# A change to a kernel

A Trainium2 kernel in raw Bass for eight cores. Each change is traced through the code before it is run; then its result is given, and at the end why.

## The inputs

From the reference program:

~~~python
kernel_name = 'mk_decoder_postln_d2_seqx_r8_bf7d46'
~~~

The reference program's inputs, by name, type and shape, before any split over the cores:

~~~text
x: float32 [32, 128, 128]
ctx_1024: float32 [32, 128, 128]
fside_BxSx4_0: float32 [32, 128, 4]
L0_attn_Wq: float32 [128, 128]
L0_attn_bq: float32 [128]
L0_attn_Wk: float32 [32, 128]
L0_attn_bk: float32 [32]
L0_attn_Wv: float32 [32, 128]
L0_attn_bv: float32 [32]
L0_attn_Wo: float32 [128, 128]
L0_attn_bo: float32 [128]
L0_xattn_Wq: float32 [128, 1024]
L0_xattn_Wk: float32 [128, 1024]
L0_xattn_Wv: float32 [128, 1024]
L0_xattn_Wo: float32 [1024, 128]
L0_ffn_switch_w: float32 [128, 8]
L0_ffn_switch_b: float32 [8]
L0_ffn_w1: float32 [8, 128, 512]
L0_ffn_b1: float32 [8, 512]
L0_ffn_w2: float32 [8, 512, 128]
L0_ffn_b2: float32 [8, 128]
L1_attn_w_qkv: float32 [3072, 128]
L1_attn_w_out: float32 [128, 1024]
L1_attn_b_out: float32 [128]
L1_xattn_Wq: float32 [1024, 128]
L1_xattn_bq: float32 [1024]
L1_xattn_Wk: float32 [1024, 128]
L1_xattn_bk: float32 [1024]
L1_xattn_Wv: float32 [1024, 128]
L1_xattn_bv: float32 [1024]
L1_xattn_Wo: float32 [128, 1024]
L1_xattn_bo: float32 [128]
L1_xattn_Wg: float32 [16, 8]
L1_xattn_bg: float32 [16]
L1_ffn_router_w: float32 [128, 8]
L1_ffn_router_b: float32 [8]
L1_ffn_w1: float32 [8, 128, 512]
L1_ffn_b1: float32 [8, 512]
L1_ffn_w2: float32 [8, 512, 128]
L1_ffn_b2: float32 [8, 128]
~~~

## The kernel

This version passes the check below. Parts that the changes do not touch are left out, as marked.

~~~python
from contextlib import ExitStack
import numpy as np
import concourse.bass as bass
from concourse import mybir
F32 = mybir.dt.float32
BF16 = mybir.dt.bfloat16
F32R = mybir.dt.float32r
I32 = mybir.dt.int32
NO_SIGN = 0x7FFFFFFF
ALU = mybir.AluOpType
ACT = mybir.ActivationFunctionType
AX = mybir.AxisListType
NCORES = 8
NB = 32 // NCORES
S = 128
# ... lines 16 to 20 left out
F = 512
FC = F // 128
# ... lines 23 to 34 left out
DIFFERENCE_AT = ((8, 1), (8, 2))
ANGLE_AT = (((8, 3), (9, 0), (9, 1)), ((9, 2), (9, 3), (10, 0)))
BOUND_AT, SINE_AT = ((10, 1), (10, 2)), (11, 3)
SCHEDULE = (
    (("rope", -1),),
    (("rope", 0),),
    (("rope", 1),),
    (("rope", 2),),
    (("rope", 3), ("cross0", -1)),
    (("rope", 4), ("cross0", 0), ("geometry", 4)),
    (("rope", 5), ("cross0", 1), ("geometry", 5), ("split0", 0)),
    (("rope", 6), ("cross0", 2), ("geometry", 6), ("split0", 1)),
    (("cross0", 3), ("experts0", -1)),
    (("experts0", 0), ("cross0", 4), ("split0", 2), ("split0", 3), ("geometry", 8)),
    (("experts0", 1), ("cross0", 5), ("levels", -2), ("values0", 0), ("geometry", 9)),
    (("experts0", 2), ("levels", -1), ("cross1", -3), ("geometry", 10)),
    (("experts0", 3), ("geometry", 11), ("levels", 0)),
    (("levels", 1), ("cross1", -2)),
    (("levels", 2),),
    (("levels", 3), ("values1", 0), ("cross1", -1)),
    (("cross1", 0), ("levels", 4), ("split1", 0)),
    (("cross1", 1), ("split1", 1)),
    (("cross1", 2), ("split1", 2)),
    (("cross1", 3), ("experts1", -1), ("split1", 3)),
    (("cross1", 4), ("experts1", 0)),
    (("cross1", 5), ("experts1", 1)),
    (("experts1", 2),),
    (("experts1", 3),),
)
class Core:
    def __init__(self, nc, stack, dram):
        self.nc, self.stack, self.dram = nc, stack, dram
        self.sems = {}
        self.freed = {}
        self.started = self.sem("constants_set")
        self.stored = self.sem("outputs_stored")
        self.bank = [stack.enter_context(nc.psum_tensor(f"bank{i}", [128, 512], F32)) for i in range(8)]
        self.x_all = self.sb("x_all", [128, NB * D])
        self.xT_all = self.sb("xT_all", [128, NB * S])
        self.cT_all = self.sb("cT_all", [128, NB * S])
        self.logits_all = self.sb("logits_all", [128, NB * E])
        self.ident = self.sb("ident", [128, 128])
        self.half_power = self.sb("half_power", [128, HB])
        self.eps_tile = self.sb("eps_tile", [128, HB])
        self.zeros = self.sb("zeros", [128, 1])
        self.quarter_turn = self.sb("quarter_turn", [128, 1])
        self.half = self.sb("half", [128, 1])
        self.dve_mark = self.sb("dve_mark", [128, 1])
        self.att_wo = self.sb("att_wo", [128, H * 64 // 128, D])
        self.att_w = [self.sb(f"att_w{n}", [128, H * 64]) for n in "qk"]
        with ExitStack() as first:
            self.att_w.append(self.sb("att_wv", [128, H * 64], stack=first))
            self.late_mem = self.sb("late_mem", [128, 4 * H * 64], stack=first)
        self.wv_low = [self.sb("wv_low0", [128, H * 64], F32R)]
        self.sb("late_wqk_place", [128, 2 * H * 64])
        self.wv_low.append(self.sb("wv_low1", [128, H * 64], F32R))
        self.sb("late_wo_place", [128, H * 64])
        self.wv_high = self.sb("wv_high", [128, H * 64], F32R)
        self.late_w = [self.late_mem[:, i * H * 64:(i + 1) * H * 64] for i in range(3)]
        self.late_wo = self.late_mem[:, 3 * H * 64:4 * H * 64].rearrange("p (c n) -> p c n", n=D)
        self.qT_mem = self.sb("qT_mem", [128, 2, 8 * 192])
        self.kT_mem = self.sb("kT_mem", [128, 2, 8 * 224])
        self.val_mem = self.sb("val_mem", [128, 2, H * 68])
        self.probs_mem = self.sb("probs_mem", [128, G, HG * S])
        self.ctx_mem = self.sb("ctx_mem", [128, 2, H, 64])
        self.ctxT_mem = self.sb("ctxT_mem", [128, 8, S])
        self.s_x = self.sem("x_loaded")
        self.s_ctx = self.sem("context_loaded")
        self.att_loaded = self.sem("att_weights_loaded")
        self.lev_loaded = self.sem("lev_weights_loaded")
        self.late_loaded = self.sem("late_weights_loaded")
        self.s_wv = [self.sem("wv_loaded0"), self.sem("wv_loaded1")]
        self.s_wvh = self.sem("wv_high_ready")
        self.s_wvl = self.sem("wv_low_ready")
    def sb(self, name, shape, dt=F32, stack=None):
        return (stack or self.stack).enter_context(self.nc.sbuf_tensor(name, shape, dt))
    def sem(self, name):
        if name not in self.sems:
            self.sems[name] = self.nc.alloc_semaphore(name)
        return self.sems[name]
# ... lines 115 to 120 stand in the diff
def value_weights(core, layer, old_read=()):
    raw = (core.att_w[2][:, :], core.late_w[2])[layer]
    def scalar(act):
        def quarter(k, g):
            if g == 2 * (1 - layer):
                act.wait_ge(core.s_wv[layer], 16)
                for read in old_read:
                    act.wait_ge(*read)
                act.activation(core.wv_high[:, :], raw, ACT.Copy).then_inc(core.s_wvh, 1)
        return quarter
    def gpsimd(pool):
        def quarter(k, g):
            if g == 2 * (1 - layer):
                pool.wait_ge(core.s_wvh, layer + 1)
                pool.tensor_tensor(core.wv_low[layer][:, :], raw, core.wv_high[:, :].bitcast(F32), ALU.subtract)\
                    .then_inc(core.s_wvl, 1)
        return quarter
    return Phase(scalar=scalar, gpsimd=gpsimd)
def three_products(pe, out, left, right):
    (lh, ll), (rh, rl) = left, right
    pe.matmul(out, lh, rh, start=True, stop=False)
    pe.matmul(out, ll, rh, start=False, stop=False)
    return pe.matmul(out, lh, rl, start=False, stop=True)
def claim(engine, before, *banks):
    freed, rank = before
    for bank in banks:
        users = [r for r in range(rank) if bank in freed.get(r, ())]
        if users:
            engine.wait_ge(*freed[users[-1]][bank])
def broadcast_rows(ap, n):
    return bass.AP(tensor=ap.tensor, offset=ap.offset, ap=[[0, n]] + [list(p) for p in ap.ap])
class Geometry:
    NJ = 8
    PB = NB // 2
    K = 64
    W = NJ * S
    ANGLE_STEPS = 5 * PB
    def __init__(self, core, emb):
        NJ, PB, W = self.NJ, self.PB, self.W
        self.core, self.dram, self.emb = core, core.dram, emb
        used = 0
        def part(n):
            nonlocal used
            used += n
            return core.late_mem[:, used - n:used]
        self.pos = part(PB * W)
        BOXES = 2 * PB * (S + NJ)
        self.boxes = part(BOXES)
        used -= BOXES
        self.lo, self.hi, self.lo_j, self.hi_j = part(PB * S), part(PB * S), part(PB * NJ), part(PB * NJ)
        self.size, self.size_j = part(PB * S), part(PB * NJ)
        self.quarter_turn = core.quarter_turn
        self.sines, self.cosines = self.pos, core.late_mem[:, PB * W:2 * PB * W]
        self.turns = self.cosines[:, (PB - 1) * W:PB * W]
        self.s_in = core.sem("geo_boxes_loaded")
        self.s_pre = core.sem("geo_prepared")
        self.s_inv = core.sem("geo_sizes_inverted")
        self.s_dist = core.sem("geo_distance_step")
        self.s_floor = core.sem("geo_floor_step")
        self.s_log = core.sem("geo_logs_ready")
        self.s_diff = core.sem("geo_difference_ready")
        self.s_ang = core.sem("geo_angle_step")
        self.s_abs = core.sem("geo_abs_ready")
        self.s_feat = core.sem("geo_features_ready")
        self.s_out = core.sem("geo_stored")
    def load(self, sp):
        sp.dma_start(self.boxes, self.dram["boxes_wide"]).then_inc(self.s_in, 16)
    def store(self, sp):
        for trig, t in enumerate((self.sines, self.cosines)):
            sp.wait_ge(self.s_feat, trig + 1)
            sp.dma_start(self.emb[:, trig, :, :].rearrange("q p w -> p q w"),
                         t.rearrange("p (q w) -> p q w", q=self.PB)).then_inc(self.s_out, 16)
    def pair(self, t, q):
        return t[:, q * self.W:(q + 1) * self.W]
    def by_pairs(self, t, q, r0, r1):
        return self.pair(t, q)[r0:r1].rearrange("p (n m) -> p n m", n=self.NJ)
    def grid(self, t, q, r0, r1):
        return t[r0:r1, q * S:(q + 1) * S].rearrange("p (a n) -> p a n", a=1).broadcast_to([r1 - r0, self.NJ, S])
    def columns(self, t, q, r0, r1):
        return t[r0:r1, q * self.NJ:(q + 1) * self.NJ].rearrange("p (n a) -> p n a", a=1)\
# ... lines 201 to 220 left out
    def vector(self, v):
# ... lines 222 to 240 left out
        def angle(q, part):
# ... lines 242 to 248 left out
            elif part == 1:
# ... lines 250 to 265 left out
        def quarter(k, g):
# ... lines 267 to 269 left out
            for q in range(self.PB):
                if (k, g) == DISTANCE_AT[q]:
                    distance(q)
                elif (k, g) == FLOOR_AT[q]:
                    floor(q)
                elif (k, g) == DIFFERENCE_AT[q]:
                    difference(q)
                elif (k, g) in ANGLE_AT[q]:
                    angle(q, ANGLE_AT[q].index((k, g)))
                elif (k, g) == BOUND_AT[q]:
                    bound(q)
        return quarter
    def scalar(self, act):
# ... lines 283 to 289 left out
        def quarter(k, g):
            if (k, g) == LOG_AT:
                logs()
            elif (k, g) == SINE_AT:
# ... lines 294 to 300 left out
class Tail:
    def __init__(self, core, st, name, bank, bias=None, router=None, x_ready=None, b0=0, done=0):
        self.core, self.bank, self.bias, self.router, self.x_ready = core, bank, bias, router, x_ready
        self.b0, self.done = b0, done
        self.steps = 3 + (bias is not None)
        sb = lambda n, shape: core.sb(f"{name}{b0}_{n}", shape, stack=st)
# ... lines 307 to 311 left out
        sem = lambda n: core.sem(f"{name}_{n}")
# ... lines 313 to 326 left out
    def residual(self, v, b):
# ... lines 328 to 332 left out
        v.tensor_tensor(self.res[:, :], self.bank[:, 0:D], self.tokens(self.core.x_all, b), ALU.add)\
# ... lines 334 to 352 left out
    def turn_x(self, pe, b, bank):
        pe.wait_ge(self.xn_ready, b + 1)
        pe.transpose(bank, self.tokens(self.core.x_all, b), self.core.ident[:, :]).then_inc(self.x_turned, 1)
    def move_xT(self, act, b, bank):
        act.wait_ge(self.x_turned, b + 1)
        act.activation(self.tokens(self.core.xT_all, b), bank, ACT.Copy).then_inc(self.x_moved, 1)
    def route(self, pe, b):
        pe.wait_ge(self.x_moved, b + 1)
        pe.matmul(self.bank[:, S:S + E], self.tokens(self.core.xT_all, b), self.router[0], start=True, stop=True)\
            .then_inc(self.logits_ready, 1)
    def move_logits(self, v, b):
        v.wait_ge(self.logits_ready, b + 1)
        lb = b % NB
        v.tensor_tensor(self.core.logits_all[:, lb * E:(lb + 1) * E], self.bank[:, S:S + E], self.router[1],
# ... lines 367 to 373 left out
def rope_phase(core, st, scratch):
# ... lines 375 to 378 left out
    bank_s, bank_p, bank_o, bank_j = core.bank[0:2], core.bank[2], core.bank[3], core.bank[4:6]
    bank_b, bank_t = core.bank[6], core.bank[7]
# ... lines 381 to 423 left out
    core.take_banks(0, bank0=(s_shift, G * NB), bank1=(s_shift, G * NB), bank2=(s_pT, G * NB), bank3=(s_raw, NB),
                    bank4=(s_mov[0], 2 * NB), bank5=(s_mov[1], NB), bank6=(s_cTm, NB), bank7=(tail.x_moved, NB))
    FIRST_LOADS = 3
    def load(sp):
        sp.dma_start(core.xT_all[:, :], dram["xT"]).then_inc(s_w, 16)
        sp.dma_start(first[:, :], dram["a0_first"]).then_inc(s_w, 16)
        sp.dma_start(core.ident[:, :], dram["identity"]).then_inc(s_w, 16)
# ... lines 431 to 433 left out
    def tensor(pe):
        def project(b, part):
# ... lines 436 to 440 left out
            if part == 2:
# ... lines 442 to 444 left out
                for r in range(4):
                    mm = pe.transpose(bank_j[1][:, r * S:(r + 1) * S],
                                      qpad[:, 4 * r:4 * r + 4, :].rearrange("p h d -> p (h d)"), core.ident[:, :])
                mm.then_inc(s_prj[1], 1)
                pe.wait_ge(s_mov[0], 2 * b + 1)
                pe.transpose(bank_j[0][:, 0:S], kpad[:, :, :].rearrange("p h d -> p (h d)"),
                             core.ident[:, :]).then_inc(s_prj[0], 1)
        def scores(b, i):
# ... lines 453 to 457 left out
            pe.matmul(bank_s[i % 2][:, :], qT[:, par, i, :], kT[:, par, :, :].rearrange("p g n -> p (g n)"),
                      start=True, stop=True).then_inc(s_scores, 1)
        def turn_probs(b, i):
# ... lines 461 to 464 left out
            for g in range(G):
                mm = pe.transpose(bank_p[:, g * S:(g + 1) * S], probs[:, i, g, :], core.ident[:, :])
# ... lines 467 to 476 left out
        def turn_back(b):
# ... lines 478 to 480 left out
            for i in range(HG):
                mm = pe.transpose(bank_b[:, i * S:(i + 1) * S], raw[:, i, :], core.ident[:, :])
            mm.then_inc(s_back, 1)
        def turn_context(b):
            pe.wait_ge(s_norm, b + 1)
            pe.transpose(bank_b[:, 0:S], ctx[:, b % 2, :, :].rearrange("p h d -> p (h d)"),
                         core.ident[:, :]).then_inc(s_cT, 1)
# ... lines 488 to 495 left out
        def warm(n):
            zero = kT[:, 1, :, :].rearrange("p g n -> p (g n)").bitcast(BF16)
            for _ in range(n):
                pe.matmul(bank_o[:, :], zero[:, 0:128], zero[:, 0:512], start=True, stop=True)
        def quarter(k, g):
# ... lines 501 to 524 left out
            elif g < 2 and 0 <= k - 1 < NB:
# ... lines 526 to 531 left out
    def vector(v):
# ... lines 533 to 557 left out
        def shift(b, g):
            t = G * b + g
            sc = bank_s[g % 2][:, :].rearrange("p (h n) -> p h n", h=HG)
# ... lines 561 to 601 left out
    def scalar(act):
# ... lines 603 to 612 left out
        def move_probs(b, i):
# ... lines 614 to 616 left out
            act.activation(probsT[:, :, i, :], bank_p[:, :].rearrange("p (g n) -> p g n", g=G), ACT.Copy)\
# ... lines 618 to 634 left out
        def quarter(k, g):
# ... lines 636 to 650 left out
            elif g < 2 and 0 <= k - 1 < NB:
# ... lines 652 to 665 left out
def cross_phase(core, st, layer, x_before, xT_before, router, emb=None, scratch=None, rest_free=None):
    dram = core.dram
    boxes = layer == 1
# ... lines 669 to 672 left out
    sb = lambda n, shape, dt=F32: core.sb(f"cross{layer}_{n}", shape, dt, stack=st)
    sem = lambda n: core.sem(f"cross_{n}")
    bank_s, bank_p, bank_t = core.bank[0:2], core.bank[2], core.bank[6]
    bank_o = core.bank[7 if boxes else 3]
    bank_g = [core.bank[5], core.bank[3]]
# ... lines 678 to 733 left out
    before = core.take_banks(
        1 + 3 * layer, bank0=(s_exp, G * BEND), bank1=(s_exp, G * BEND), bank2=(s_pT, G * BEND),
        bank4=(s_mov[1 if boxes else 0], FILLS * BEND), bank6=(tail.logits_moved, BEND),
        **(dict(bank7=(s_cTm, 2 * BEND), bank5=(s_gated, G * NB), bank3=(s_gated, G * NB)) if boxes
           else dict(bank3=(s_cTm, 2 * BEND), bank5=(s_mov[1], FILLS * BEND))))
    def bank_j(b, k):
        return core.bank[5 if k == 1 and (not boxes or b == B0) else 4]
# ... lines 741 to 760 left out
    def tensor(pe):
        def fill(k, b, n):
            if boxes and b > B0 and k == 1:
                pe.wait_ge(s_mov[0], FILLS * b + n + 1)
            elif boxes and b > B0 and (b, n) != (B0 + 1, 0):
                pe.wait_ge(s_mov[1], FILLS * b + n)
            elif b > 0 or n > 0:
                pe.wait_ge(s_mov[k], FILLS * b + n)
        def project(b, part, banks):
# ... lines 770 to 774 left out
            for k in banks:
# ... lines 776 to 783 left out
                elif boxes:
# ... lines 785 to 792 left out
        def scores(b, g):
# ... lines 794 to 798 left out
            for i in range(HG):
                for odd in range(2):
                    h = head(g + odd, i)
                    c, r = h // 2, HD * (h % 2)
                    mm = pe.matmul(bank_s[odd][:, i * S:(i + 1) * S], qT[r:r + HD, par, c, :],
# ... lines 804 to 811 left out
                    pe.wait_ge(s_mov[1], FILLS * (b + 1))
            if lb > 0 or g > 0:
                pe.wait_ge(s_gated, G * lb + g)
            h0 = 8 * (g // 2)
            for X in range(2):
                pe.matmul(bank_g[X][:, :], ones[:, :], bg_wide[:, h0:h0 + 8, :].rearrange("p h n -> p (h n)"),
                          start=True, stop=False, skip_group_check=True)
                for j in range(4):
                    out = bank_g[X][:, :].rearrange("p (h n) -> p h n", h=8)
                    mm = pe.matmul(out[:, :, 16 * j:16 * j + 16], feats[:, par, 4 * X + j, :],
                                   wbox[:, h0:h0 + 8, :], start=False, stop=(j == 3), skip_group_check=True)
            mm.then_inc(s_box, 1)
        def turn_probs(b, g):
            t = G * b + g
            pe.wait_ge(s_norm, t + 1)
            if t > 0:
                pe.wait_ge(s_pT, t)
            for i in range(HG):
                mm = pe.transpose(bank_p[:, i * S:(i + 1) * S], probs[:, g, i, :], core.ident[:, :])
            mm.then_inc(s_turn, 1)
        def weigh_values(b, half):
            pe.wait_ge(s_pT, G * b + 2 * half + 2)
            if b > 0 or half > 0:
                pe.wait_ge(s_cTm, 2 * b + half)
            if half == 0:
                for k in range(2):
                    pe.wait_ge(s_mov[k], FILLS * (b + 1))
            for cc in range(4):
                for odd in range(2):
                    h = 8 * half + 2 * cc + odd
                    mm = pe.matmul(bank_o[HD * odd:HD * odd + HD, cc * S:(cc + 1) * S], val[:, b % 2, h, :],
                                   probsT[:, h, :], start=True, stop=True)
            mm.then_inc(s_ctx, 1)
        def project_out(b):
            pe.wait_ge(s_cTm, 2 * (b + 1))
            if b > B0:
                tail.bank_free(pe, b - 1)
            elif boxes:
                pe.wait_ge(s_bias, 3)
            for c in range(CH):
                mm = pe.matmul(bank_t[:, 0:D], ctxT[:, c, :], wo[:, c, :], start=(c == 0), stop=(c == CH - 1))
            mm.then_inc(tail.out_ready, 1)
        def turn_x(b):
            pe.wait_ge(tail.res_step, tail.before(b) + 1)
            tail.turn_x(pe, b, bank_t[:, 0:S])
        def fold_value_bias():
            pe.wait_ge(s_bias, 1)
            for c in range(CH):
                mm = pe.matmul(bank_t[:, 3 * D:4 * D], bv_wide[:, c, :], wo[:, c, :], start=(c == 0),
                               stop=(c == CH - 1))
            mm.then_inc(s_bias, 1)
        def quarter(k, g):
            b = B0 + k
            now, last, older = 0 <= k < NB, 0 <= k - 1 < NB, k >= 2
            if k <= -2:
                return
            if k == -1:
                if g == 0:
                    pe.wait_ge(s_w, 16 * len(wl))
                    pe.wait_ge(core.s_ctx, 16)
                    pe.wait_ge(*w_loaded)
                    if boxes:
                        pe.wait_ge(s_bg, 10)
                    claim(pe, before, 4, 5)
                project(B0, g, (0, 1))
                return
            if k == 0:
                claim(pe, before, *((0, 1), (5, 3) if boxes else (), (2,), ())[g])
            if k == 1:
                claim(pe, before, *((7 if boxes else 3,), (6,), (), ())[g])
                if boxes and g == 1:
                    fold_value_bias()
            if now and g % 2 == 0:
                scores(b, g)
            if now and boxes and g % 2 == 1:
                box_weights(b, g - 1)
            if k + 1 < NB and boxes and g > 0:
                project(b + 1, g - 1, (1,))
            if last and g % 2 == 0:
# ... lines 891 to 896 stand in the diff
                turn_probs(b - 1, g + 2)
# ... lines 898 to 903 stand in the diff
        return quarter
    def vector(v):
        def empty(b, part):
            if part == 3:
                return
            par = b % 2
            v.wait_ge(s_prj[1], FILLS * b + part + 1)
            if part == 2:
                v.tensor_copy(val[:, par, 8:16, 0:HD], bank_j(b, 1)[:, :].rearrange("p (h d) -> p h d", d=HD))\
                    .then_inc(s_mov[1], 1)
                return
            dst = (qT, kT)[part][:, par, 4:8, :]
            if boxes:
                bb = (bq, bk)[part][:, 4:8].rearrange("p (c a) -> p c a", a=1).broadcast_to([128, 4, S])
                v.scalar_tensor_tensor(out=dst, in0=bank_j(b, 1)[:, :].rearrange("p (c n) -> p c n", c=4),
                                       scalar=(SCALE, 1.0)[part], in1=bb, op0=ALU.mult, op1=ALU.add)\
                    .then_inc(s_mov[1], 1)
            else:
                v.tensor_scalar(dst.rearrange("p c n -> p (c n)"), bank_j(b, 1)[:, :], (SCALE, 1.0)[part], None,
                                ALU.mult).then_inc(s_mov[1], 1)
        def gate(b, g):
            lb = b - B0
            v.wait_ge(s_exp, G * b + g + 1)
            if g % 2 == 0:
                v.wait_ge(s_box, 2 * lb + g // 2 + 1)
            for X in range(2):
                p = probs[:, g, :, 64 * X:64 * X + 64]
                box = bank_g[X][:, :].rearrange("p (h n) -> p h n", h=8)[:, g % 2:8:2, :]
                ins = v.scalar_tensor_tensor(out=p, in0=box, scalar=CLIP, in1=p, op0=ALU.max, op1=ALU.mult)
            ins.then_inc(s_gated, 1)
            v.wait_ge(s_gated, G * lb + g + 1)
            v.tensor_reduce(sums[:, g, :], probs[:, g, :, :], AX.X, ALU.add).then_inc(s_sum, 1)
        def largest(b, g):
            t = G * b + g
            v.wait_ge(s_scores, t + 1)
            if t >= 2:
                v.wait_ge(s_exp, t - 1)
            v.tensor_reduce(top[:, g % 2, :], bank_s[g % 2][:, :].rearrange("p (h n) -> p h n", h=HG), AX.X, ALU.max,
                            negate=True).then_inc(s_top, 1)
        def normalise_probs(b, g):
            t = G * b + g
            if boxes:
                gate(b, g)
                v.wait_ge(s_sum, G * (b - B0) + g + 1)
            else:
                v.wait_ge(s_exp, t + 1)
            v.reciprocal(inv[:, g, :], sums[:, g, :]).then_inc(s_inv, 1)
            v.wait_ge(s_inv, t + 1)
            v.tensor_tensor(probs[:, g, :, :], probs[:, g, :, :], inv[:, g, :].rearrange("p (h a) -> p h a", a=1)
                            .broadcast_to([128, HG, S]), ALU.mult).then_inc(s_norm, 1)
        def move_context(b, half):
            v.wait_ge(s_ctx, 2 * b + half + 1)
            if half == 0 and b > B0:
                v.wait_ge(tail.out_ready, b)
            v.tensor_copy(ctxT[:, 4 * half:4 * half + 4, :].rearrange("p c n -> p (c n)"), bank_o[:, :])\
                .then_inc(s_cTm, 1)
        def split_box_bias():
            v.wait_ge(s_w, 16 * len(wl))
            v.tensor_scalar(bq[:, :], bq[:, :], SCALE, None, ALU.mult).then_inc(s_bq, 1)
            v.memset(ones[:, :], 1.0).then_inc(s_bg, 1)
            v.memset(bg_wide[:, :, :], 0.0).then_inc(s_bg, 1)
            n = 2
            for part in range(3):
                v.tensor_copy(bg_part[:, part, :], bg_rest[:, :]).then_inc(s_bg, 1)
                n += 1
                v.wait_ge(s_bg, n)
                if part < 2:
                    v.tensor_tensor(bg_rest[:, :], bg_rest[:, :], bg_part[:, part, :], ALU.subtract)\
                        .then_inc(s_bg, 1)
                    n += 1
                    v.wait_ge(s_bg, n)
            for part in range(3):
                r = 32 * part
                v.tensor_copy(bg_wide[r:r + 1, :, :], bg_part[r:r + 1, part, :].rearrange("p (h n) -> p h n", n=1)
                              .broadcast_to([1, H, 64])).then_inc(s_bg, 1)
        def quarter(k, g):
            b = B0 + k
            now, last, older = 0 <= k < NB, 0 <= k - 1 < NB, k >= 2
            if k == -3:
                if g == 1:
# ... lines 984 to 998 left out
            def normalise_previous():
                if now and g > 0:
                    normalise_probs(b, g - 1)
                elif last and g == 0:
# ... lines 1003 to 1026 left out
    def scalar(act):
# ... lines 1028 to 1046 left out
        def move_probs(b, g):
# ... lines 1048 to 1051 left out
            act.activation(probsT[:, h0:h0 + 7:2, :], bank_p[:, :].rearrange("p (h n) -> p h n", h=HG), ACT.Copy)\
                .then_inc(s_pT, 1)
        def exponentials(b, g):
# ... lines 1055 to 1058 left out
            for i in range(HG):
                at, minus_top = bank_s[g % 2][:, i * S:(i + 1) * S], top[:, g % 2, i:i + 1]
# ... lines 1061 to 1072 left out
        def quarter(k, g):
# ... lines 1074 to 1093 left out
            elif g < 2 and last:
# ... lines 1095 to 1117 left out
class Experts:
    GATE_STEPS, GATE_EXP = (9, 18), (2, 8)
    def __init__(self, core):
        self.core = core
# ... lines 1122 to 1125 left out
        self.w2 = sb("experts_w2", [128, E, FC, D])
        self.b1 = sb("experts_b1", [128, 2, E, FC])
# ... lines 1128 to 1131 left out
        self.hid = sb("experts_hidden", [128, 2, FC, TB])
# ... lines 1133 to 1157 left out
        self.s_a = sem("activated")
# ... lines 1159 to 1188 left out
                .then_inc(self.s_w2, 16)
    def split(self, layer):
        def scalar(act):
            def quarter(k, g):
                n = E // 2 * layer + k
                if g == 1:
                    act.wait_ge(self.s_w1[n % 2], 16 * (n // 2 + 1))
                    if layer > 0:
                        act.wait_ge(self.s_h, 2 * E * HALVES * layer)
                    act.activation(self.w1h[:, k, :], self.w1[:, n % 2, :], ACT.Copy).then_inc(self.s_w1h, 1)
            return quarter
        def gpsimd(pool):
            def quarter(k, g):
                n = E // 2 * layer + k
                if g == 2:
                    pool.wait_ge(self.s_w1h, n + 1)
                    pool.tensor_tensor(self.w1l[:, k, :], self.w1[:, n % 2, :], self.w1h[:, k, :].bitcast(F32),
                                       ALU.subtract).then_inc(self.s_w1l, 1)
            return quarter
        return Phase(scalar=scalar, gpsimd=gpsimd)
    def layer(self, layer, tail, tail_batches):
        core = self.core
        top2 = layer == 1
        func = ACT.Relu if top2 else ACT.Gelu_apprx_tanh
        bank_h, at_y = core.bank[0:2], (3, 5) if top2 else (7,)
        STEPS = E * HALVES
        before = core.take_banks(2 + 3 * layer, bank0=(self.s_a, FC * STEPS * (layer + 1)),
                                 bank1=(self.s_a, FC * STEPS * (layer + 1)),
                                 **{f"bank{n}": (self.s_acc, STEPS * (layer + 1)) for n in at_y})
        def step_of(k, g):
            tile, e = HALVES * layer + k // 2, 4 * (k % 2) + g
            return tile, e, E * tile + e
        def tokens(t, tile):
            c0 = (tile % HALVES) * TB
            return t[:, c0:c0 + TB]
        def gate_steps(tile):
            return sum(HALVES * n for n in self.GATE_STEPS[:layer]) + (tile % HALVES) * self.GATE_STEPS[layer]
        def hidden_chunk(c):
            return bank_h[c // 2][:, (c % 2) * TB:(c % 2 + 1) * TB]
        def y_half(i):
            return core.bank[at_y[i % len(at_y)]][:, (i % 2) * TB:(i % 2 + 1) * TB]
        def tensor(pe):
            def hidden(tile, e, i):
                pe.wait_ge(self.s_w1l, E // 2 * layer + e // 2 + 1)
                if e == 0:
                    pe.wait_ge(self.s_xl, tile + 1)
                xh, xl = self.xh[:, tile % 2, :], self.xl[:, tile % 2, :]
                for half in range(2):
                    if i > 0:
                        pe.wait_ge(self.s_a, FC * (i - 1) + 2 * half + 2)
                    for c in (2 * half, 2 * half + 1):
                        cs = slice((e % 2) * F + c * 128, (e % 2) * F + (c + 1) * 128)
                        wh, wl = self.w1h[:, e // 2, cs], self.w1l[:, e // 2, cs]
                        pe.matmul(hidden_chunk(c), wh, xh, start=True, stop=False)
                        pe.matmul(hidden_chunk(c), wh, xl, start=False, stop=False)
                        mm = pe.matmul(hidden_chunk(c), wl, xh, start=False, stop=True)
                    mm.then_inc(self.s_h, 1)
            def values(i):
                e = i % E
                pe.wait_ge(self.s_a, FC * (i + 1))
                if i >= len(at_y):
                    pe.wait_ge(self.s_acc, i + 1 - len(at_y))
                for t in range(HB):
                    for c in range(FC):
                        mm = pe.matmul(y_half(i)[:, t * D:(t + 1) * D], self.hid[:, i % 2, c, t * S:(t + 1) * S],
                                       self.w2[:, e, c, :], start=(c == 0), stop=(c == FC - 1))
                mm.then_inc(self.s_y, 1)
            def quarter(k, g):
                tile, e, i = step_of(k, g)
                first, last = i % STEPS == 0, i % STEPS == STEPS - 1
                if k == -1:
                    return
                if first:
                    pe.wait_ge(self.s_small, 16 * 3)
                    pe.wait_ge(self.s_w2, 16 * E * (layer + 1))
                    claim(pe, before, 0, 1)
                hidden(tile, e, i)
                if first:
                    claim(pe, before, *at_y)
# ... lines 1268 to 1273 stand in the diff
            def high(tile):
                act.wait_ge(tail.x_moved, tail_batches + HB * (tile % HALVES + 1))
                act.activation(self.xh[:, tile % 2, :], tokens(core.xT_all, tile), ACT.Copy).then_inc(self.s_xh, 1)
            def exponentials(tile):
                act.wait_ge(self.s_gate, gate_steps(tile) + self.GATE_EXP[layer])
                if top2:
                    act.activation(self.m_e[:, :], self.m_d[:, :], ACT.Exp).then_inc(self.s_gexp, 1)
                else:
                    act.activation(self.t_b[:, :, :], self.t_c[:, :, :], ACT.Exp).then_inc(self.s_gexp, 1)
            def quarter(k, g):
                tile, e, i = step_of(k, g)
                if k == -1:
                    if g == 3:
                        act.wait_ge(self.s_small, 16 * 3)
                        high(tile + 1)
                        exponentials(tile + 1)
                        if not top2:
                            act.preload_act_table(func)
                    return
                if e == 0 and i % STEPS > 0:
                    exponentials(tile)
                    if not top2:
                        act.preload_act_table(func)
                elif e == E - 1 and i % STEPS < STEPS - 1:
                    high(tile + 1)
                for c in range(FC):
                    act.wait_ge(self.s_h, 2 * i + c // 2 + 1)
                    act.activation(self.hid[:, i % 2, c, :], hidden_chunk(c), func,
                                   bias=self.b1[:, layer, e, c:c + 1]).then_inc(self.s_a, 1)
                if e == E - 1 and i % STEPS < STEPS - 1 and not top2:
                    act.preload_act_table(ACT.Exp)
            return quarter
        def vector(v):
            def low(tile):
                v.wait_ge(self.s_xh, tile + 1)
                v.tensor_tensor(self.xl[:, tile % 2, :], tokens(core.xT_all, tile),
                                self.xh[:, tile % 2, :].bitcast(F32), ALU.subtract).then_inc(self.s_xl, 1)
            def choose(tile, part):
                n = gate_steps(tile)
                if part == 1:
                    n += 8 if top2 else 6
                lb = HB * (tile % HALVES)
                t_a, t_b, t_c = self.t_a, self.t_b, self.t_c
                m_a, m_b, m_c, m_d, m_e = self.m_a, self.m_b, self.m_c, self.m_d, self.m_e
                gates = self.gates[:, tile % 2, :, :]
                lg = core.logits_all[:, lb * E:(lb + HB) * E].rearrange("p (b e) -> p b e", e=E)
                rank = self.order[:, :].rearrange("p (a e) -> p a e", a=1).broadcast_to([128, HB, E])
                def step(ins):
                    nonlocal n
                    n += 1
                    ins.then_inc(self.s_gate, 1)
                def did(ins):
                    step(ins)
                    v.wait_ge(self.s_gate, n)
                def wide(t):
                    return t[:, :].rearrange("p (b a) -> p b a", a=1).broadcast_to([128, HB, E])
                def first_of_largest(source, top, pick):
                    did(v.tensor_tensor(pick, source, wide(top), ALU.is_equal))
                    did(v.tensor_tensor(t_a[:, :, :], pick, rank, ALU.mult))
                    did(v.tensor_reduce(m_b[:, :], t_a[:, :, :], AX.X, ALU.max))
                    did(v.tensor_tensor(pick, t_a[:, :, :], wide(m_b), ALU.is_equal))
                if part == 0:
                    v.wait_ge(tail.logits_moved, tail_batches + HB * (tile % HALVES + 1))
                    did(v.tensor_reduce(m_a[:, :], lg, AX.X, ALU.max))
                    if not top2:
                        step(v.tensor_tensor(t_c[:, :, :], lg, wide(m_a), ALU.subtract))
                    first_of_largest(lg, m_a, gates)
                    if top2:
                        did(v.scalar_tensor_tensor(out=t_b[:, :, :], in0=gates, scalar=NEG, in1=lg, op0=ALU.mult,
                                                   op1=ALU.add))
                        did(v.tensor_reduce(m_c[:, :], t_b[:, :, :], AX.X, ALU.max))
                        step(v.tensor_tensor(m_d[:, :], m_c[:, :], m_a[:, :], ALU.subtract))
                elif not top2:
                    v.wait_ge(self.s_gexp, tile + 1)
                    did(v.tensor_reduce(m_c[:, :], t_b[:, :, :], AX.X, ALU.add))
                    did(v.reciprocal(m_c[:, :], m_c[:, :]))
                    did(v.tensor_tensor(gates, gates, wide(m_c), ALU.mult))
                else:
                    first_of_largest(t_b[:, :, :], m_c, t_c[:, :, :])
                    v.wait_ge(self.s_gexp, tile + 1)
# ... lines 1354 to 1397 left out
            def quarter(k, g):
# ... lines 1399 to 1418 left out
                elif e == E - 1:
# ... lines 1420 to 1439 left out
def levels_phase(core, st, x_before):
# ... lines 1441 to 1448 left out
    bank_s, bank_j, bank_x = core.bank[2:4], core.bank[4:6], core.bank[6]
    bank_o, bank_t = core.bank[0:2], core.bank[7]
# ... lines 1451 to 1500 left out
    before = core.take_banks(3, bank0=(s_norm, G * NB), bank1=(s_norm, G * NB), bank2=(s_shift, 2 * NB),
                             bank3=(s_shift, 2 * NB), bank4=(s_mov[0], FILLS * NB), bank5=(s_mov[1], FILLS * NB),
                             bank6=(tail.x_moved, NB), bank7=(tail.res_step, tail.before(NB)))
# ... lines 1504 to 1516 left out
    def bank_to_store(copy, par, f):
        bank = bank_j[f % 2]
        h0 = 4 * (f % 2)
        if f < 4:
            return copy((qT, kT)[f // 2][:, par, h0:h0 + 4, COARSE:WIDE], bank[:, :].rearrange("p (c n) -> p c n", c=4))
        return copy(val[:, par, 2 * h0:2 * h0 + 8, 0:HD], bank[:, :].rearrange("p (h d) -> p h d", d=HD))
    def tensor(pe):
        def turn_in(b):
# ... lines 1525 to 1527 left out
            pe.transpose(bank_x[:, (b % 2) * S:(b % 2 + 1) * S], core.x_all[:, b * D:(b + 1) * D],
                         core.ident[:, :]).then_inc(s_in, 1)
# ... lines 1530 to 1537 left out
        def scores(b, X):
# ... lines 1539 to 1543 left out
            for c in range(CH):
                for j in range(4):
                    p = 32 * j
                    pe.matmul(bank_s[X][p:p + 32, 32 * c:32 * c + 32], qT[r:r + 64, par, c, COARSE + p:COARSE + p + 32],
                              kT[r:r + 64, par, c, COARSE + p:COARSE + p + 32], start=True, stop=True)
        def coarse_scores(b, X):
            r, par = 64 * X, b % 2
            pe.wait_ge(s_pool, COARSE_STEPS * (b + 1))
            for c in range(CH):
                q, k = qT[r:r + 64, par, c, :], kT[r:r + 64, par, c, :]
                for j in range(3):
                    p = 32 * j
                    out = bank_s[X][p:p + 32, 256 + 32 * c:288 + 32 * c].rearrange("p (a n) -> p a n", a=2)
# ... lines 1557 to 1593 left out
        def turn_context(b, half):
# ... lines 1595 to 1599 left out
            for c in range(4 * half, 4 * half + 4):
                mm = pe.transpose(bank_t[:, (c % 4) * S:(c % 4 + 1) * S],
                                  ctx[:, b % 2, :, :].rearrange("p h d -> p (h d)")[:, c * 128:(c + 1) * 128],
                                  core.ident[:, :])
            mm.then_inc(s_cT, 1)
        def project_out(b):
            pe.wait_ge(s_cTm, 2 * (b + 1))
            for c in range(CH):
                mm = pe.matmul(bank_t[:, 0:D], ctxT[:, c, :], wo[:, c, :], start=(c == 0), stop=(c == CH - 1))
            mm.then_inc(tail.out_ready, 1)
        def quarter(k, g):
            more = k + 1 < NB
            if k == -2:
                return
            if k == -1:
                if g == 1:
                    pe.wait_ge(s_w, 16 * len(wl))
                    pe.wait_ge(core.lev_loaded, 48)
                    claim(pe, before, 4, 5, 6)
                    turn_in(0)
                    turn_in(1)
                elif g == 2:
                    project(0, 0, 1, 2, 3)
                elif g == 3:
                    project(0, 4, 5)
                return
            if k == NB:
                if g == 0:
                    turn_context(k - 1, 1)
                    turn_x(k - 2)
                elif g == 1:
                    project_out(k - 1)
                elif g == 2:
                    turn_x(k - 1)
                return
            if g == 0:
                if k == 0:
                    claim(pe, before, 2, 3)
                    pe.wait_ge(s_set, SETS)
                    scores(0, 0)
                    coarse_scores(0, 0)
                if k == 1:
                    turn_in(3)
                if more:
                    project(k + 1, 0)
                if k >= 1:
                    if k == 1:
                        claim(pe, before, 7)
                    turn_context(k - 1, 0)
                if more:
                    project(k + 1, 1)
                else:
                    turn_context(k - 1, 1)
            elif g == 1:
                if k == 0:
                    scores(0, 1)
                    coarse_scores(0, 1)
                elif more:
                    turn_context(k - 1, 1)
                if more:
                    project(k + 1, 2)
                if k >= 2:
                    turn_x(k - 2)
                if more:
                    project(k + 1, 3)
                if k >= 1:
                    project_out(k - 1)
            elif g == 2:
                if more:
                    project(k + 1, 4)
                if k > 0:
                    weigh_values(k, 0)
                if k > 0:
                    weigh_values(k, 1)
                if k > 0 and more:
                    scores(k + 1, 0)
            else:
                if k == 0:
                    claim(pe, before, 0, 1)
                    weigh_values(0, 0)
                    scores(1, 0)
                    weigh_values(0, 1)
                if more:
                    project(k + 1, 5)
                if more:
# ... lines 1685 to 1690 stand in the diff
                    scores(k + 1, 1)
# ... lines 1692 to 1697 stand in the diff
        def move_in(b):
            act.wait_ge(s_in, b + 1)
            act.activation(xT_in[:, b % 2, :], bank_x[:, (b % 2) * S:(b % 2 + 1) * S], ACT.Copy).then_inc(s_xe, 1)
        def high(b):
            act.wait_ge(s_xe, b + 1)
            if b > 0:
                for k in range(2):
                    act.wait_ge(s_prj[k], FILLS * b)
            act.activation(x_parts[0][:, :], xT_in[:, b % 2, :], ACT.Copy).then_inc(s_xh, 1)
        def exponentials(b, X):
            act.wait_ge(s_shift, 2 * b + X + 1)
            act.activation(probs[:, X, :, :].rearrange("p h n -> p (h n)"),
                           shifted[:, X, :, :].rearrange("p h n -> p (h n)"), ACT.Exp,
                           scale=float(HD) ** -0.5).then_inc(s_exp, 1)
        def empty(b, *fills):
            if b >= NB:
                return
            for f in fills:
                act.wait_ge(s_prj[f % 2], FILLS * b + f // 2 + 1)
                bank_to_store(lambda o, i: act.activation(o, i, ACT.Copy), b % 2, f).then_inc(s_mov[f % 2], 1)
        def move_context(b, half):
            act.wait_ge(s_cT, 2 * b + half + 1)
            act.activation(ctxT[:, 4 * half:4 * half + 4, :].rearrange("p c n -> p (c n)"), bank_t[:, :], ACT.Copy)\
                .then_inc(s_cTm, 1)
        def quarter(k, g):
            if k == -2:
                return
            if k == -1:
                if g == 1:
                    move_in(0)
                    move_in(1)
                elif g == 2:
                    high(0)
                    empty(0, 0, 1, 2, 3)
                elif g == 3:
                    empty(0, 4, 5)
                return
            if k == NB:
                if g == 0:
                    move_context(k - 1, 1)
                    tail.move_xT(act, k - 2, bank_x[:, 2 * S:3 * S])
                elif g == 2:
                    tail.move_xT(act, k - 1, bank_x[:, 2 * S:3 * S])
                return
            if g == 0:
                if k + 1 < NB:
                    high(k + 1)
                empty(k + 1, 0)
                if k == 1:
                    move_in(3)
                if k >= 1:
                    move_context(k - 1, 0)
                empty(k + 1, 1)
                if k > 0:
                    exponentials(k, 1)
                if k == NB - 1:
                    move_context(k - 1, 1)
            elif g == 1:
                if k == 0:
                    exponentials(0, 0)
                    exponentials(0, 1)
                elif k < NB - 1:
                    move_context(k - 1, 1)
                empty(k + 1, 2)
                if k >= 2:
                    tail.move_xT(act, k - 2, bank_x[:, 2 * S:3 * S])
                empty(k + 1, 3)
            elif g == 2:
                empty(k + 1, 4)
            else:
                empty(k + 1, 5)
                if k == 0:
                    move_in(2)
                if k + 1 < NB:
                    exponentials(k + 1, 0)
                else:
                    move_context(k, 0)
        return quarter
    def vector(v):
        def low(b):
# ... lines 1778 to 1780 left out
        def shift(b, X):
# ... lines 1782 to 1784 left out
            scores = bank_s[X][:, :].rearrange("p (l h n) -> p l h n", l=2, h=8)
# ... lines 1786 to 1831 left out
        def quarter(k, g):
            if k == -2:
                return
            if k == -1:
                if g == 2:
# ... lines 1837 to 1839 left out
                    for X in range(2):
                        v.memset(bank_s[X][96:128, 256:512], 0.0).then_inc(s_set, 1)
# ... lines 1842 to 1845 left out
                elif g == 3:
                    v.wait_ge(s_set, SETS)
                return
            if k == NB:
                if g == 0:
                    tail.normalise(v, k - 2)
                elif g == 1:
                    tail.residual(v, k - 1)
                elif g == 2:
# ... lines 1855 to 1863 left out
            elif g == 1:
# ... lines 1865 to 1871 left out
            elif g == 2:
# ... lines 1873 to 1882 left out
    def gpsimd(pool):
# ... lines 1884 to 1904 left out
        def quarter(k, g):
# ... lines 1906 to 1911 left out
            if k == -1:
                if g == 2:
                    coarse(0, 0)
                elif g == 3:
# ... lines 1916 to 1927 left out
            elif g == 2:
# ... lines 1929 to 1940 left out
def decoder_kernel(nc, dram, out, emb):
    with ExitStack() as stack:
        core = Core(nc, stack, dram)
# ... lines 1944 to 1960 left out
        with nc.Block() as block:
            @block.sync
            def _(sp):
# ... lines 1964 to 2000 left out
            def _(pe):
                run(phases, lambda p: p.tensor, pe)
            @block.scalar
            def _(act):
                run(phases, lambda p: p.scalar, act)
            @block.vector
            def _(v):
                run(phases, lambda p: p.vector, v)
            @block.gpsimd
            def _(pool):
# ... lines 2011 to 2044 left out
def host_arrays(x, ctx_1024, fside_BxSx4_0, **w):
# ... lines 2046 to 2082 left out
    for p, n in (("f0", "L0_ffn_"), ("f1", "L1_ffn_")):
# ... lines 2084 to 2086 left out
        c[p + "_b1"] = a[n + "b1"].reshape(E, FC, 128).transpose(2, 0, 1).reshape(128, E * FC)
# ... lines 2088 to 2095 left out
    for core in range(NCORES):
# ... lines 2097 to 2105 left out
~~~

## The check

Each version is built for the chip and then run in the instruction-level simulator with its race detector on. The run must end, and the outputs must be finite and agree with the reference within bounds. A version can fail by a data race, a semaphore race, a deadlock, NaN or inf, wrong values, a read of memory that it has not written, or a refusal by the build. The simulator fills memory that was never written with NaN and refuses most reads of bytes that still belong to an earlier tile.

## Change 1, to the kernel above

~~~diff
--- before.py
+++ after.py
@@ -115,6 +115,10 @@
     def wait_apart(self, v, sem, value):
         v.wait_ge(sem, value)
         v.tensor_copy(self.dve_mark[:, :], self.eps_tile[:, 0:1])
+    def keep_busy(self, pe, bank, n):
+        halves = self.ident[:, :].bitcast(BF16)
+        for _ in range(n):
+            pe.matmul(bank[:, 0:256], halves[:, 0:128], halves[:, 0:256], start=True, stop=True)
     def take_banks(self, rank, **of):
         self.freed[rank] = {int(name[4:]): told for name, told in of.items()}
         return self.freed, rank
@@ -891,6 +895,8 @@
                 weigh_values(b - 1, g // 2)
             if g == 2 and older:
                 tail.route(pe, b - 2)
+            if boxes and (k, g) == (NB, 1):
+                core.keep_busy(pe, core.bank[4], 12)
             if g >= 2 and now:
                 turn_probs(b, g - 2)
             elif g < 2 and last:
@@ -898,6 +904,10 @@
             if k + 1 < NB:
                 project(b + 1, g, (0,) if boxes else (0, 1))
             if g == 1 and older:
+                if boxes and k == NB:
+                    core.keep_busy(pe, core.bank[4], 7)
+                elif not boxes and k in (NB - 1, NB + 1):
+                    core.keep_busy(pe, core.bank[7] if k == NB - 1 else bank_p, 8)
                 turn_x(b - 2)
             if g == 3 and last:
                 project_out(b - 1)
@@ -1268,6 +1278,9 @@
                 else:
                     values(i - 1)
                 if last:
+                    if not top2:
+                        pe.wait_ge(self.s_a, FC * (i + 1))
+                        core.keep_busy(pe, bank_h[0], 12)
                     values(i)
             return quarter
         def scalar(act):
@@ -1685,6 +1698,8 @@
                     coarse_scores(k + 1, 0)
                 if k == 0:
                     turn_in(2)
+                if not more:
+                    core.keep_busy(pe, bank_s[0], 7)
                 weigh_values(k, 2)
                 weigh_values(k, 3)
                 if more:
@@ -1692,6 +1707,7 @@
                 if more:
                     coarse_scores(k + 1, 1)
                 if not more:
+                    core.keep_busy(pe, bank_s[0], 5)
                     turn_context(k, 0)
         return quarter
     def scalar(act):
~~~

### Trace

1. The hunks in order.
   - A new helper `keep_busy` runs n matmuls into `bank[:, 0:256]`. Both operands are bf16 views of `core.ident`, with `start=True, stop=True`, and no wait or increment.
   - Cross phase, layer 1 only, `(k, g) == (NB, 1)`: 12 matmuls into bank 4.
   - Cross phase at `g == 1 and older`: layer 1 at k=4 puts 7 into bank 4. Layer 0 at k=3 puts 8 into bank 7, and at k=5 puts 8 into `bank_p`, which is bank 2.
   - Experts, layer 0 only, on the last step: a wait on `s_a`, then 12 into `bank_h[0]`, which is bank 0.
   - Levels, k=3, g=3: 7 and then 5 into `bank_s[0]`, which is bank 2.

2. Legality of the operands. `ident` is `[128, 128]` F32, so its bf16 view has 256 columns. `halves[:, 0:128]` and `halves[:, 0:256]` both fit. The output is 256 fp32, or 1 KiB, inside one 2 KiB bank, and the bank is F32. The same kind of bitcast feeds `warm`. `ident` is filled by the DMA of rope's load, and rope's transposes read it on this same queue rows earlier. The halves of 1.0 are 0 and 1.0 in bf16, so nothing is NaN. No group is left open in any target bank: `three_products` and the hidden groups end with `stop=True`.

3. Cross1, bank 4, k=4. The suspicion is whether a fill there may still be unread by ScalarE or VectorE. `bank_j` gives bank 4 to fills of both kinds. The last batch is B0+3, projected by k=2 and 3 (`k + 1 < NB` stops it after k=2). At k=4, g=0, PE runs `weigh_values(b - 1, 0)`, whose `half == 0` branch waits `s_mov[k] >= FILLS * (b + 1)` for both k, with b there being the last batch. So every fill of bank 4 has been copied out before g=1. In the later rows only experts1 runs beside it, with banks 0, 1 and 3, 5. Bank 4 has no later owner, so both hunks of cross1 close.

4. Cross0, k=3, g=1, bank 7. Cross0 never owns this bank: its `take_banks` names 0, 1, 2, 4, 6, 3, 5. Its previous owner is rope, released by `(tail.x_moved, NB)`, i.e. 4. No claim stands in front of the new matmuls. Is PE already behind that release? Rope's last entry is k=6, in the row of cross0 k=2. In the next row at g=0, PE runs `weigh_values(2, 0)`, which waits `s_pT >= 4*2 + 0 + 2 = 10`. The tenth increment is ScalarE's copy of batch 2, g=1, turned by PE at cross0 k=2, g=3 (`g >= 2 and now`). `scores(3, 0)` stands nearby too, needing the fills of batch 3, and those queries use rope's `xT_all`. ScalarE's queue is strict FIFO by the Trainium skill's PSUM page, and rope stands first in the tuple of that row. Rope's `move_xT` for batch 3 thus precedes the copy. The exact quarter of that move, and the waits of `project`, are in left-out lines, but rope ends in that row. VectorE's residual read of bank 7 comes before `xn_ready`, which comes before the turn and the move.

5. Bank 7 afterwards. Experts0 takes it one row later (k=0), first written by `values`, a PE instruction on the same queue. VectorE reads it only after `s_y`. PE matmuls start and complete in program order (same page), and `start=(c == 0)` overwrites the junk.

6. Cross0, k=5, g=1, bank 2. The old contents: the last `turn_probs` is at k=4, g=1. At k=4, g=2, `weigh_values(3, 1)` waits `s_pT >= 12 + 2 + 2 = 16`, all of them. That side closes.

7. The next writer of bank 2 is VectorE, not PE: `v.memset(bank_s[X][96:128, 256:512], 0.0)` at levels k=-1, g=2. A claim against cross0 gives only `s_pT >= 16`, which can be true before the new matmuls run. Can the memset meet them in bank 2? The columns differ, but a PSUM collision goes by bank and quadrant. Cross0 k=5 is in the row before levels k=-1. After the junk at g=1, PE issues `turn_x(3)`, and at g=2 `tail.route(pe, 3)`, incrementing `logits_ready` to 4. VectorE's `move_logits(3)` waits `logits_ready >= 4`. Its call is in left-out lines, but cross0 has no entry after k=5, so it precedes levels k=-1 on VectorE's queue. Since PE matmuls complete in order, the increment from the route covers the eight junk matmuls. The memset therefore comes after them.

8. Experts0, last step. STEPS = 16, so i = 15. The added wait is `s_a >= 4*16 = 64`. `hidden(15)` has been issued before it, so ScalarE has both `s_h` increments it needs for its four activations. Their `hid` slot, i % 2 = 1, last served step 13, whose values were issued long before. The wait is met, and `values(15)` opens with the same `pe.wait_ge(self.s_a, FC * (i + 1))`, so no cycle arises. At 64, all reads of banks 0 and 1 are finished. Levels k=0, g=3 stands after experts0 in the same row and writes banks 0 and 1 from PE, so the junk precedes it.

9. Levels, k=3, g=3, bank 2. The last scores into it are `scores(3, 0)`, at k=2, g=2, plus the coarse ones. The reader is VectorE's `shift(3, 0)`, raising `s_shift` to 7. ScalarE's `exponentials(3, 0)` waits `s_shift >= 7`, and PE at k=3, g=2 runs `weigh_values(3, 0)` and `(3, 1)`, which consume those probabilities. Its wait lines are left out, but the value product cannot be correct without following exponentials and so shift. With `more` false no new scores are written. The second batch of 5 has the same cover.

10. Bank 2 after levels. Cross1 claims it at k=0, g=2, one row later, through PE's `turn_probs`, on the same queue. Cross1 k=-1, in the same row as levels k=3, claims only 4 and 5, and `split_box_bias` touches SBUF alone. No VectorE or ScalarE access of bank 2 stands in between.

11. Weighing. No new increment exists, so semaphore counts stay as they were. The one new wait repeats a following one. The riskiest access is the junk in bank 2 at cross0 k=5 against VectorE's memset, closed by `logits_ready` through `tail.route`. Next is bank 7 at cross0 k=3, closed through ScalarE's order and `s_pT`. The forecast is a pass, with some doubt left for waits in left-out lines.

Verdict before the run: it passes the check (chance of passing: 88 in 100).

### Result

The version passed the check. It also gave the right result on a Trainium2 chip.

## Why change 1 passed

A near version failed with a data race:

~~~text
PsumBankConflict: PSUM bank conflict (core 0): Activation READ(bank2) and the earlier PE WRITE(bank2) both use PSUM bank 2, partitions 0-31, and nothing orders them: the earlier instruction is PE instruction #495 and engine Activation is only synchronized with PE instructions through #487.
Prior Instruction I-918 :  PE Matmult out=[dt.float32@bank2_set:[[512, 128], [1, 256]]] in=[dt.bfloat16@ident_set:[[256, 128], [1, 256]], dt.bfloat16@ident_set:[[256, 128], [1, 128]]] start_tensor_calc=True stop_tensor_calc=True tile_size=(128, 128) tile_position=(0, 0) 
[cut]
~~~

From that version to this one:

~~~diff
--- before.py
+++ after.py
@@ -907,5 +907,5 @@
                 if boxes and k == NB:
                     core.keep_busy(pe, core.bank[4], 7)
-                elif not boxes and k >= NB - 1:
+                elif not boxes and k in (NB - 1, NB + 1):
                     core.keep_busy(pe, core.bank[7] if k == NB - 1 else bank_p, 8)
                 turn_x(b - 2)
~~~

The easiest place to break is layer 0's `bank_p`, bank 2. At k=4, g=1, PE issues `turn_probs(b - 1, g + 2)`; its last transpose increments `s_turn`, and ScalarE's `move_probs` then reads the bank. The helper carries no wait or increment.

The near version's `k >= NB - 1` also admitted k=4, so eight dummy matmuls followed those transposes directly into bank 2. The message fits: Activation reads bank 2, the conflicting bf16 matmul on `ident` is PE #495, and Activation is synchronised only through #487. The gap is 8, the helper's count, so #487 is likely the transpose carrying `s_turn`.

`k in (NB - 1, NB + 1)` leaves k=3, which uses bank 7, and k=5. Before k=5, `weigh_values(3, 1)` has waited for `s_pT` at 4·3 + 2 + 2 = 16, so every copy out of bank 2 is done. The later levels memset of bank 2 is held, likely, by `tail.route(pe, 3)` raising `logits_ready` to 4 behind the dummy matmuls; VectorE's call stands in left-out lines.

The rule comes from the message and the Trainium skill's PSUM page: two engines must not use one bank and quadrant unordered. That page also has PE matmuls completing in order.

The trace in hindsight. The forecast was right. Step 6 decided it: the last `turn_probs` is at k=4, g=1, and `s_pT >= 16` is waited for before k=5. Step 7 covered the next writer of the bank.

Step 3 is false where it says "projected by k=2 and 3": `if k + 1 < NB` with NB = 4 allows batch B0+3 only at k=2. Its closing wait stands.

Steps 4, 7 and 9 rested partly on left-out lines: rope's last move of x, VectorE's `move_logits` call, and the waits in levels' `weigh_values`. The pass settles that the simulator found no unordered access there; the separate chip run gave the right result.

To carry over. When unsynchronised dummy matmuls are put into a live PSUM bank, check for each trip of the condition whether the bank's last real result has already been read by the other engine, since the producer's increment does not cover matmuls issued after it.
